# Pacing the GpSimd gather and scatter loop with a filler memset into spare scratch inside X

A Trainium2 kernel in raw Bass, reviewed for correctness before it was run.

## The reference

~~~python
import numpy as np
import jax
import jax.numpy as jnp
def _softmax(x, axis=-1):
    return jax.nn.softmax(x, axis=axis)
def _gelu(x):
    return jax.nn.gelu(x, approximate=True)
def _silu(x):
    return jax.nn.silu(x)
def _sigmoid(x):
    return jax.nn.sigmoid(x)
def _layernorm(x, axis=-1, eps=1e-05):
    m = jnp.mean(x, axis=axis, keepdims=True)
    v = jnp.var(x, axis=axis, keepdims=True)
    return (x - m) / jnp.sqrt(v + eps)
def _scatter_add(tgt, idx, src, axis=0):
    return tgt.at[idx].add(src)
def _segment_sum(src, seg, n):
    return jax.ops.segment_sum(src, seg, n)
kernel_name = 'mk_gnn_preln_d4_gnn_r8_5c6352'
def setup_inputs(seed: int=0):
    np.random.seed(seed)
    _w = jnp.asarray
    def _rec_inputs():
        import jax
        import jax.numpy as jnp
        _gk = jax.random.key(seed)
        x = -0.0001126 + 1 * jax.random.normal(jax.random.fold_in(_gk, 1), (3750, 256), jnp.float32)
        _s = jax.random.randint(jax.random.fold_in(_gk, 2), (30000,), 0, 3750, jnp.int32)
        _d = jax.random.randint(jax.random.fold_in(_gk, 3), (30000,), 0, 3750, jnp.int32)
        _loop = jnp.arange(3750, dtype=jnp.int32)
        src = jnp.concatenate([_s, _d, _loop])
        dst = jnp.concatenate([_d, _s, _loop])
        _o = jnp.argsort(dst, stable=True)
        src = src[_o]
        dst = dst[_o]
        edge_attr_64 = 0.000279952 + 1.00013 * jax.random.normal(jax.random.fold_in(_gk, 13), (63750, 64), jnp.float32)
        edge_type_8 = jax.random.randint(jax.random.fold_in(_gk, 15), (63750,), 0, 8, jnp.int32)
        return (x, src, dst, edge_attr_64, edge_type_8)
    x, src, dst, edge_attr_64, edge_type_8 = _rec_inputs()
    def _L0_gnn_setup():
        import jax, jax.numpy as jnp
        import numpy as np
        N_NODES = 3750
        N_EDGES = 60000
        IN_FEAT = 256
        OUT_FEAT = 256
        N_RELS = 8
        N_HEADS = 4
        HEAD_DIM = OUT_FEAT // N_HEADS
        LEAKY_SLOPE = 0.2
        key = jax.random.key(seed)
        ks = jax.random.split(key, 8)
        inputs = jax.random.normal(ks[0], (N_NODES, IN_FEAT), dtype=jnp.float32)
        conv_weights = jax.random.normal(ks[1], (N_RELS, N_HEADS, IN_FEAT, HEAD_DIM), dtype=jnp.float32) * (1.0 / np.sqrt(IN_FEAT))
        attn_l = jax.random.normal(ks[2], (N_RELS, N_HEADS, HEAD_DIM), dtype=jnp.float32) * 0.1
        attn_r = jax.random.normal(ks[3], (N_RELS, N_HEADS, HEAD_DIM), dtype=jnp.float32) * 0.1
        h_bias = jax.random.normal(ks[4], (OUT_FEAT,), dtype=jnp.float32) * 0.02
        edge_src = jax.random.randint(ks[5], (N_EDGES,), 0, N_NODES, dtype=jnp.int32)
        edge_dst = jax.random.randint(ks[6], (N_EDGES,), 0, N_NODES, dtype=jnp.int32)
        edge_type = jax.random.randint(ks[7], (N_EDGES,), 0, N_RELS, dtype=jnp.int32)
        return {'inputs': inputs, 'conv_weights': conv_weights, 'attn_l': attn_l, 'attn_r': attn_r, 'h_bias': h_bias, 'edge_src': edge_src, 'edge_dst': edge_dst, 'edge_type': edge_type}
    _L0_gnn_all = _L0_gnn_setup()
    _L0_gnn_in = {k: v for k, v in _L0_gnn_all.items() if k in ('conv_weights', 'attn_l', 'attn_r', 'h_bias')}
    del _L0_gnn_all
    def _L1_gnn_setup():
        import jax, jax.numpy as jnp
        import numpy as np
        N_NODES = 12500
        N_EDGES = 400000
        IN_CH = 256
        N_CLUSTERS = 10
        def _gcn_conv(h, W, bias, edge_index, n_nodes):
            h = h @ W
            loop = jnp.arange(n_nodes, dtype=edge_index.dtype)
            src = jnp.concatenate([edge_index[0], loop])
            dst = jnp.concatenate([edge_index[1], loop])
            deg = jax.ops.segment_sum(jnp.ones_like(dst, dtype=h.dtype), dst, num_segments=n_nodes)
            dinv = jnp.where(deg > 0, jax.lax.rsqrt(deg), 0.0)
            norm = dinv[src] * dinv[dst]
            msg = h[src] * norm[:, None]
            out = jax.ops.segment_sum(msg, dst, num_segments=n_nodes)
            return out + bias
        key = jax.random.key(seed)
        k1, k2, k3, k4 = jax.random.split(key, 4)
        x = jax.random.normal(k1, (N_NODES, IN_CH), dtype=jnp.float32)
        edge_index = jax.random.randint(k2, (2, N_EDGES), 0, N_NODES, dtype=jnp.int64)
        batch = jnp.zeros((N_NODES,), dtype=jnp.int64)
        W = jax.random.normal(k3, (IN_CH, N_CLUSTERS), dtype=jnp.float32) * (1.0 / np.sqrt(IN_CH))
        bias = jnp.zeros((N_CLUSTERS,), dtype=jnp.float32)
        cluster_emb = jax.random.normal(k4, (N_CLUSTERS, IN_CH), dtype=jnp.float32) * 0.1
        return {'x': x, 'edge_index': edge_index, 'batch': batch, 'W': W, 'bias': bias, 'cluster_emb': cluster_emb}
    _L1_gnn_all = _L1_gnn_setup()
    _L1_gnn_in = {k: v for k, v in _L1_gnn_all.items() if k in ('W', 'bias', 'cluster_emb')}
    del _L1_gnn_all
    def _L2_gnn_setup():
        import jax, jax.numpy as jnp
        import numpy as np
        N = 12500
        E = 40000
        CIN = 256
        EDIM = 64
        EEMB = 256
        H = 1024
        LN_EPS = 1e-05
        def _ln(x, g, b):
            m = jnp.mean(x, axis=-1, keepdims=True)
            v = jnp.var(x, axis=-1, keepdims=True)
            return (x - m) * jax.lax.rsqrt(v + LN_EPS) * g + b
        key = jax.random.key(seed)
        ks = jax.random.split(key, 16)
        def w(k, i, o):
            return (jax.random.normal(k, (i, o), jnp.float32) / np.sqrt(i)).astype(jnp.float32)
        return {'x': jax.random.normal(ks[0], (N, CIN), jnp.float32), 'edge_index': jax.random.randint(ks[1], (2, E), 0, N, dtype=jnp.int64), 'edge_attr': jax.random.normal(ks[2], (E, EDIM), jnp.float32), 'eps': jnp.float32(0.0), 'ee_w1': w(ks[3], EDIM, EEMB), 'ee_b1': jnp.zeros((EEMB,), jnp.float32), 'ee_w2': w(ks[4], EEMB, CIN), 'ee_b2': jnp.zeros((CIN,), jnp.float32), 'w1': w(ks[5], CIN, H), 'b1': jnp.zeros((H,), jnp.float32), 'g1': jnp.ones((H,), jnp.float32), 'be1': jnp.zeros((H,), jnp.float32), 'w2': w(ks[6], H, H), 'b2': jnp.zeros((H,), jnp.float32), 'g2': jnp.ones((H,), jnp.float32), 'be2': jnp.zeros((H,), jnp.float32), 'w3': w(ks[7], H, CIN), 'b3': jnp.zeros((CIN,), jnp.float32), 'bn_g': jnp.ones((CIN,), jnp.float32), 'bn_b': jnp.zeros((CIN,), jnp.float32)}
    _L2_gnn_all = _L2_gnn_setup()
    _L2_gnn_in = {k: v for k, v in _L2_gnn_all.items() if k in ('eps', 'ee_w1', 'ee_b1', 'ee_w2', 'ee_b2', 'w1', 'b1', 'g1', 'be1', 'w2', 'b2', 'g2', 'be2', 'w3', 'b3', 'bn_g', 'bn_b')}
    del _L2_gnn_all
    def _L3_gnn_setup():
        import jax, jax.numpy as jnp
        import numpy as np
        EPS = 1e-05
        N_NODES = 1250
        N_EDGES = 40000
        D_IN = 256
        D_OUT = 256
        key = jax.random.key(seed)
        k_x, k_e, k_wl, k_bl, k_wr = jax.random.split(key, 5)
        x = jax.random.normal(k_x, (N_NODES, D_IN), dtype=jnp.float32)
        edge_index = jax.random.randint(k_e, (2, N_EDGES), 0, N_NODES, dtype=jnp.int64)
        gamma = jnp.ones((D_IN,), dtype=jnp.float32)
        beta = jnp.zeros((D_IN,), dtype=jnp.float32)
        s = 1.0 / np.sqrt(D_IN)
        W_l = jax.random.uniform(k_wl, (D_OUT, D_IN), dtype=jnp.float32, minval=-s, maxval=s)
        b_l = jax.random.uniform(k_bl, (D_OUT,), dtype=jnp.float32, minval=-s, maxval=s)
        W_r = jax.random.uniform(k_wr, (D_OUT, D_IN), dtype=jnp.float32, minval=-s, maxval=s)
        return {'x': x, 'edge_index': edge_index, 'gamma': gamma, 'beta': beta, 'W_l': W_l, 'b_l': b_l, 'W_r': W_r}
    _L3_gnn_all = _L3_gnn_setup()
    _L3_gnn_in = {k: v for k, v in _L3_gnn_all.items() if k in ('gamma', 'beta', 'W_l', 'b_l', 'W_r')}
    del _L3_gnn_all
    return {'x': x, 'src': src, 'dst': dst, 'edge_attr_64': edge_attr_64, 'edge_type_8': edge_type_8, 'L0_gnn_conv_weights': _L0_gnn_in['conv_weights'], 'L0_gnn_attn_l': _L0_gnn_in['attn_l'], 'L0_gnn_attn_r': _L0_gnn_in['attn_r'], 'L0_gnn_h_bias': _L0_gnn_in['h_bias'], 'L1_gnn_W': _L1_gnn_in['W'], 'L1_gnn_bias': _L1_gnn_in['bias'], 'L1_gnn_cluster_emb': _L1_gnn_in['cluster_emb'], 'L2_gnn_eps': _L2_gnn_in['eps'], 'L2_gnn_ee_w1': _L2_gnn_in['ee_w1'], 'L2_gnn_ee_b1': _L2_gnn_in['ee_b1'], 'L2_gnn_ee_w2': _L2_gnn_in['ee_w2'], 'L2_gnn_ee_b2': _L2_gnn_in['ee_b2'], 'L2_gnn_w1': _L2_gnn_in['w1'], 'L2_gnn_b1': _L2_gnn_in['b1'], 'L2_gnn_g1': _L2_gnn_in['g1'], 'L2_gnn_be1': _L2_gnn_in['be1'], 'L2_gnn_w2': _L2_gnn_in['w2'], 'L2_gnn_b2': _L2_gnn_in['b2'], 'L2_gnn_g2': _L2_gnn_in['g2'], 'L2_gnn_be2': _L2_gnn_in['be2'], 'L2_gnn_w3': _L2_gnn_in['w3'], 'L2_gnn_b3': _L2_gnn_in['b3'], 'L2_gnn_bn_g': _L2_gnn_in['bn_g'], 'L2_gnn_bn_b': _L2_gnn_in['bn_b'], 'L3_gnn_gamma': _L3_gnn_in['gamma'], 'L3_gnn_beta': _L3_gnn_in['beta'], 'L3_gnn_W_l': _L3_gnn_in['W_l'], 'L3_gnn_b_l': _L3_gnn_in['b_l'], 'L3_gnn_W_r': _L3_gnn_in['W_r']}
def reference(x, src, dst, edge_attr_64, edge_type_8, L0_gnn_conv_weights, L0_gnn_attn_l, L0_gnn_attn_r, L0_gnn_h_bias, L1_gnn_W, L1_gnn_bias, L1_gnn_cluster_emb, L2_gnn_eps, L2_gnn_ee_w1, L2_gnn_ee_b1, L2_gnn_ee_w2, L2_gnn_ee_b2, L2_gnn_w1, L2_gnn_b1, L2_gnn_g1, L2_gnn_be1, L2_gnn_w2, L2_gnn_b2, L2_gnn_g2, L2_gnn_be2, L2_gnn_w3, L2_gnn_b3, L2_gnn_bn_g, L2_gnn_bn_b, L3_gnn_gamma, L3_gnn_beta, L3_gnn_W_l, L3_gnn_b_l, L3_gnn_W_r):
    import jax
    import jax.numpy as jnp
    def _L0_gnn_ref(inputs, conv_weights, attn_l, attn_r, h_bias, edge_src, edge_dst, edge_type):
        import jax, jax.numpy as jnp
        import numpy as np
        N_NODES = 3750
        N_EDGES = 60000
        IN_FEAT = 256
        OUT_FEAT = 256
        N_RELS = 8
        N_HEADS = 4
        HEAD_DIM = OUT_FEAT // N_HEADS
        LEAKY_SLOPE = 0.2
        feat_all = jnp.einsum('ni,rhid->rnhd', inputs, conv_weights)
        feat_src_e = feat_all[edge_type, edge_src]
        feat_dst_e = feat_all[edge_type, edge_dst]
        el = jnp.sum(feat_src_e * attn_l[edge_type], axis=-1)
        er = jnp.sum(feat_dst_e * attn_r[edge_type], axis=-1)
        e = jax.nn.leaky_relu(el + er, negative_slope=LEAKY_SLOPE)
        m = jax.ops.segment_max(e, edge_dst, num_segments=N_NODES)
        ex = jnp.exp(e - m[edge_dst])
        denom = jax.ops.segment_sum(ex, edge_dst, num_segments=N_NODES)
        alpha = ex / denom[edge_dst]
        h = jax.ops.segment_sum(alpha[..., None] * feat_src_e, edge_dst, num_segments=N_NODES)
        h = h.reshape(N_NODES, OUT_FEAT) + h_bias
        return h
    def _L1_gnn_ref(x, edge_index, batch, W, bias, cluster_emb):
        import jax, jax.numpy as jnp
        import numpy as np
        N_NODES = 12500
        N_EDGES = 400000
        IN_CH = 256
        N_CLUSTERS = 10
        def _gcn_conv(h, W, bias, edge_index, n_nodes):
            h = h @ W
            loop = jnp.arange(n_nodes, dtype=edge_index.dtype)
            src = jnp.concatenate([edge_index[0], loop])
            dst = jnp.concatenate([edge_index[1], loop])
            deg = jax.ops.segment_sum(jnp.ones_like(dst, dtype=h.dtype), dst, num_segments=n_nodes)
            dinv = jnp.where(deg > 0, jax.lax.rsqrt(deg), 0.0)
            norm = dinv[src] * dinv[dst]
            msg = h[src] * norm[:, None]
            out = jax.ops.segment_sum(msg, dst, num_segments=n_nodes)
            return out + bias
        n_nodes = x.shape[0]
        h = x + jnp.sum(cluster_emb, axis=0)
        logits = _gcn_conv(h, W, bias, edge_index, n_nodes)
        s = jax.nn.softmax(logits, axis=1)
        p = s @ cluster_emb
        return x + p
    def _L2_gnn_ref(x, edge_index, edge_attr, eps, ee_w1, ee_b1, ee_w2, ee_b2, w1, b1, g1, be1, w2, b2, g2, be2, w3, b3, bn_g, bn_b):
        import jax, jax.numpy as jnp
        import numpy as np
        N = 12500
        E = 40000
        CIN = 256
        EDIM = 64
        EEMB = 256
        H = 1024
        LN_EPS = 1e-05
        def _ln(x, g, b):
            m = jnp.mean(x, axis=-1, keepdims=True)
            v = jnp.var(x, axis=-1, keepdims=True)
            return (x - m) * jax.lax.rsqrt(v + LN_EPS) * g + b
        n = x.shape[0]
        sl = jnp.arange(n, dtype=edge_index.dtype)
        ei = jnp.concatenate([edge_index, jnp.stack([sl, sl], axis=0)], axis=1)
        ea = jnp.concatenate([edge_attr, jnp.zeros((n, edge_attr.shape[1]), edge_attr.dtype)], axis=0)
        src, dst = (ei[0], ei[1])
        e = jax.nn.relu(ea @ ee_w1 + ee_b1) @ ee_w2 + ee_b2
        msg = x[src] + e
        agg = jax.ops.segment_sum(msg, dst, num_segments=n)
        h = (1.0 + eps) * x + agg
        h = jax.nn.relu(_ln(h @ w1 + b1, g1, be1))
        h = jax.nn.relu(_ln(h @ w2 + b2, g2, be2))
        y = h @ w3 + b3
        out = x + y
        out = _ln(out, bn_g, bn_b)
        return jax.nn.relu(out)
    def _L3_gnn_ref(x, edge_index, gamma, beta, W_l, b_l, W_r):
        import jax, jax.numpy as jnp
        import numpy as np
        EPS = 1e-05
        N_NODES = 1250
        N_EDGES = 40000
        D_IN = 256
        D_OUT = 256
        mu = jnp.mean(x, axis=-1, keepdims=True)
        var = jnp.mean(jnp.square(x - mu), axis=-1, keepdims=True)
        h = (x - mu) * jax.lax.rsqrt(var + EPS) * gamma + beta
        h = jax.nn.relu(h)
        src, dst = (edge_index[0], edge_index[1])
        n = h.shape[0]
        msg = h[src]
        summed = jax.ops.segment_sum(msg, dst, num_segments=n)
        deg = jax.ops.segment_sum(jnp.ones((src.shape[0],), dtype=h.dtype), dst, num_segments=n)
        agg = summed / jnp.maximum(deg, 1.0)[:, None]
        return agg @ W_l.T + b_l + h @ W_r.T
    edge_index = jnp.stack([src, dst])
    batch0 = jnp.zeros((3750,), jnp.int32)
    h = jnp.maximum(_layernorm(x, axis=-1), 0.0)
    x = x + _L0_gnn_ref(h, L0_gnn_conv_weights, L0_gnn_attn_l, L0_gnn_attn_r, L0_gnn_h_bias, src, dst, edge_type_8)
    h = jnp.maximum(_layernorm(x, axis=-1), 0.0)
    x = x + _L1_gnn_ref(h, edge_index, batch0, L1_gnn_W, L1_gnn_bias, L1_gnn_cluster_emb)
    h = jnp.maximum(_layernorm(x, axis=-1), 0.0)
    x = x + _L2_gnn_ref(h, edge_index, edge_attr_64, L2_gnn_eps, L2_gnn_ee_w1, L2_gnn_ee_b1, L2_gnn_ee_w2, L2_gnn_ee_b2, L2_gnn_w1, L2_gnn_b1, L2_gnn_g1, L2_gnn_be1, L2_gnn_w2, L2_gnn_b2, L2_gnn_g2, L2_gnn_be2, L2_gnn_w3, L2_gnn_b3, L2_gnn_bn_g, L2_gnn_bn_b)
    h = jnp.maximum(_layernorm(x, axis=-1), 0.0)
    x = x + _L3_gnn_ref(h, edge_index, L3_gnn_gamma, L3_gnn_beta, L3_gnn_W_l, L3_gnn_b_l, L3_gnn_W_r)
    return x
_drawn_inputs = setup_inputs
def setup_inputs(seed=0):
    import zlib
    import numpy as np
    out = dict(_drawn_inputs(seed))
    spreads = {'L1_gnn_bias': (0.0, 2.0),
     'L2_gnn_ee_b1': (0.0, 0.468),
     'L2_gnn_ee_b2': (0.0, 0.293),
     'L2_gnn_b1': (0.0, 2.0),
     'L2_gnn_g1': (1.0, 0.2),
     'L2_gnn_be1': (0.0, 0.336),
     'L2_gnn_b2': (0.0, 0.304),
     'L2_gnn_g2': (1.0, 0.2),
     'L2_gnn_be2': (0.0, 0.375),
     'L2_gnn_b3': (0.0, 0.1),
     'L2_gnn_bn_g': (1.0, 0.2),
     'L2_gnn_bn_b': (0.0, 0.1),
     'L3_gnn_gamma': (1.0, 0.2),
     'L3_gnn_beta': (0.0, 0.52)}
    factors = {'L0_gnn_h_bias': 2.868,
     'L1_gnn_W': 7.094,
     'L1_gnn_cluster_emb': 3.139,
     'L3_gnn_b_l': 3.859}
    for name, (base, spread) in spreads.items():
        noise = np.random.default_rng([zlib.crc32(name.encode()), seed]).standard_normal(out[name].shape)
        drawn = base * np.exp(spread * noise) if base else spread * noise
        out[name] = jnp.asarray(drawn.astype(out[name].dtype))
    for name, factor in factors.items():
        out[name] = (out[name] * factor).astype(out[name].dtype)
    return out
~~~

## The kernel before

This version passed the check below.

Parts that the change does not touch are left out, as marked.

~~~python
from contextlib import ExitStack
import concourse.bass as bass
from concourse import mybir
P = 128
F32 = mybir.dt.float32
BF16 = mybir.dt.bfloat16
I32 = mybir.dt.int32
ALU = mybir.AluOpType
ACT = mybir.ActivationFunctionType
AX = mybir.AxisListType.X
DVE = mybir.EngineType.DVE
PE = mybir.EngineType.PE
BIG = 1e30
LN_EPS = 1e-5
class Steps:
    def __init__(self, eng, sem):
        self.eng, self.sem, self.n, self.u, self.per = eng, sem, 0, None, 0
    def __call__(self, ins):
        self.n += 1
        ins.then_inc(self.sem, 1)
        self.eng.wait_ge(self.sem, self.n if self.u is None else self.u * self.per + self.n)
    def enter(self, u, per):
        self.u, self.per, self.first = u, per, self.n
    def leave(self, trips):
        assert self.n - self.first == self.per, (self.n - self.first, self.per)
        self.n, self.u = self.first + trips * self.per, None
def gnn(nc, x, src, dst, edge_attr, edge_type, conv_w, attn_l, attn_r, h_bias, gcn_w, gcn_b, cluster,
        eps, ee_w1, ee_b1, ee_w2, ee_b2, w1, b1, g1, be1, w2, b2, g2, be2, w3, b3, bn_g, bn_b,
        gamma, beta, w_l, b_l, w_r, out):
    N, D = x.shape
    E = src.shape[0]
    R, H, _, DH = conv_w.shape
    RH = R * H
    K = gcn_w.shape[1]
    HID = w1.shape[1]
    ED = edge_attr.shape[1]
    KH = HID // P
    NT = -(-N // P)
    NJ = NT // 2
    NTAIL = N - (NT - 1) * P
    NPAD = NT * P
    LB, LT = 4, 125
    T = LB * LT
    IT = T // 10
    IL = IT // 2
    EFULL = E // P
    ETAIL = E - EFULL * P
    AW = NPAD + 40
    assert D == 2 * P and R * D == 2048 and NT % 2 == 0 and AW >= N + P and T * P >= E and EFULL == T - 2
    RW = D + H
    NB = 20
    NS = T // NB
    HB_ = H * NB
    assert NS * NB == T and R * RW * 2 + 4096 <= 8256
    PAD_DST = 8000.0
    feat_d = nc.dram_tensor("feat_d", (NPAD, R * RW), F32).ap()
    h2_d = nc.dram_tensor("h2_d", (NPAD, D), F32).ap()
    AD = 512 + NPAD
    TR = T - 1
    NE = T // 4
    K3 = 3 * K
    GR = 167
    a_d = nc.dram_tensor("a_d", (NPAD, AD), BF16).ap()
    rel_d = nc.dram_tensor("rel_d", (T * P,), BF16).ap()
    key_d = nc.dram_tensor("key_d", (T * P,), F32).ap()
    xb_d = nc.dram_tensor("xb_d", (NPAD, D), F32).ap()
    with ExitStack() as ctx:
        def sb(name, shape, dt=F32):
            return ctx.enter_context(nc.sbuf_tensor(name, shape, dt))
        def sem(name):
            return ctx.enter_context(nc.semaphore(name))
        PS = ctx.enter_context(nc.psum_tensor("PS", [P, 8, 512], F32))
        X = sb("X", [P, NT, D])
        SUMS = sb("SUMS", [P, 5, AW])
        SL = sb("SL", [P, 10, D])
        OHB = sb("OHB", [P, 1280])
        AL = sb("AL", [P, 2048])
        BG = sb("BG", [P, 15872])
        DREL = sb("DREL", [P, T + 5])
        IDXST = sb("IDXST", [P, T], I32)
        IDXS = sb("IDXS", [P, T], I32)
        BASE = sb("BASE", [1, T], I32)
        VAL = sb("VAL", [P, T], BF16)
        IDENT = sb("IDENT", [P, P])
        IOTA = sb("IOTA", [P, P])
        IOTP = sb("IOTP", [P, 2])
        EPSC = sb("EPSC", [P, 1])
        W1A = sb("W1A", [ED + 1, D])
        EW2 = sb("EW2", [P, 2, D])
        GW = sb("GW", [P, 2, K])
        CE = sb("CE", [K, D])
        CW = sb("CW", [P, K])
        GB = sb("GB", [P, K])
        STAT = sb("STAT", [P, 2, 12])
        XST = sb("XST", [P, NT, 6])
        MV = sb("MV", [P, NT, 2])
        RS = sb("RS", [P, NT])
        NBI = sb("NBI", [P, NT])
        DG = sb("DG", [P, NT])
        COL = sb("COL", [P, 16])
        COL8 = sb("COL8", [P, 4, KH])
        SM = sb("SM", [P, 2, 8])
        YM = sb("YM", [P, 2, 8])
        QC = sb("QC", [LT, 4, LB])
        QI = sb("QI", [LT, 2, LB], I32)
        ONES = sb("ONES", [P, P])
        ACC, HS = SUMS[:, 0:3, :], SUMS[:, 3:5, :]
        AG = SUMS[:, 1:3, :]
        DEG = SUMS[:, 0, :]
        B2C, B1C, CSUM, CB2, SC2 = COL[:, 0:2], COL[:, 2:4], COL[:, 4:6], COL[:, 6:8], COL[:, 8:9]
        ACF = ACC.rearrange("p a n -> p (a n)")
        HSF = HS.rearrange("p a n -> p (a n)")
        XF = X[:, :, :].rearrange("p t n -> p (t n)")
        SLF = SL[:, :, :].rearrange("p a n -> p (a n)")
        WALL = ACF[:, 0:4096].rearrange("p (c n) -> p c n", c=2)
        ATT = ACF[:, 4096:8192].rearrange("p (i n) -> p i n", i=2)
        STAGE = ACF[:, 4096:4096 + 2 * R * RW].rearrange("p (i r n) -> p i r n", i=2, r=R)
        D80 = ACF[0:HB_, 8256:8256 + NS * P].bitcast(I32).rearrange("p (b e) -> p b e", e=P)
        TF, STF = (HSF[0:LT, 5280 + 512 * i:5792 + 512 * i] for i in range(2))
        RELQ = HSF[0:LT, 6304:6560].bitcast(BF16)
        KFR, KBR, JNR = (HSF[0:1, 5280 + 264 * i:5544 + 264 * i].bitcast(BF16)[:, 0:NS * (NB + 1)]
                         .rearrange("o (b k) -> o b k", b=NS) for i in range(3))
        DI, SI, TI = (SLF[0:LT, 512 * i:512 * i + 512].bitcast(I32) for i in range(3))
        DF, SF = (SLF[0:LT, 1536 + 512 * i:2048 + 512 * i] for i in range(2))
        RELF = SLF[0:LT, 0:512]
        TM = HSF[:, 0:T * R].rearrange("p (t r) -> p t r", r=R)
        OHT = HSF[:, 4000:5280].bitcast(BF16).rearrange("p (h q e) -> p h q e", h=2, q=2)
        ELS = HSF[:, 6560:6560 + NT * RH].rearrange("p (t r) -> p t r", r=RH)
        CONT = SLF[0:HB_, 0:1614].bitcast(BF16)[:, 0:NS * (P + 1)].rearrange("p (b e) -> p b e", b=NS)
        HB = SLF[:, 1664:1664 + D]
        EXT = SLF[:, 1920:1920 + 2 * NB * (H + 1)].rearrange("p (i k c) -> p i k c", i=2, k=NB)
        SEL = SLF[0:HB_, 2120:2504].rearrange("p (c n) -> p c n", c=3)
        ET = XF[:, 0:HB_]
        FS, MX, GX = (XF[0:HB_, 128 + P * i:256 + P * i] for i in range(3))
        ARG, EXS = XF[0:HB_, 512:513 + P], XF[0:HB_, 704:705 + P]
        SFR, SBR, KF4, KB4 = (XF[0:1, 896 + 128 * i:896 + 128 * i + H * (NB + 1)] for i in range(4))
        CFB = XF[0:1, 1408:1408 + 2 * HB_].rearrange("o (i n) -> o i n", i=2)
        FOLLOWS, FOLLOWED, JOINS = (XF[0:1, 1600 + 264 * i:1864 + 264 * i].bitcast(BF16)[:, 0:NS * (NB + 1)]
                                    .rearrange("o (b k) -> o b k", b=NS) for i in range(3))
        SOFT_TILES = 10
        H3 = 3 * (H + 1)
        EXW = 65
        EXB = [v.bitcast(BF16) for v in (SLF[:, 1664:1839], BG[:, 15600:15775])]
        EXR = XF[:, 7528:7528 + NB * (H + 1)].rearrange("p (k c) -> p k c", k=NB)
        DEN = OHB[:, 0:NT * (H + 1)].rearrange("p (t c) -> p t c", t=NT)
        RDN = OHB[:, 1024:1024 + NT * H].rearrange("p (t h) -> p t h", h=H)
        CT = 3
        SOON = CT * IT
        CB = 20
        LEAD = 85
        NG = 3
        GT = NT // NG
        HOME_LAG = GT + 3
        KEY, MULT = XF[:, 2560:2560 + T], XF[:, 3060:3060 + T]
        KEYT = HSF[0:LT, 6816:7328]
        SAME = XF[:, 3560:3688].bitcast(BF16).rearrange("p (i n) -> p i n", i=2)
        BROW = OHB[0:1, 320:320 + T]
        RING = BG[:, 0:3 * NB * RW].rearrange("p (i k n) -> p i k n", i=3, k=NB)
        HT = BG[:, 0:2 * NPAD].rearrange("p (c n) -> p c n", c=2)
        SA = BG[:, 2 * NPAD:15872]
        RB = [v.bitcast(BF16).rearrange("p (h e) -> p h e", h=2) for v in (SA[:, 6144:6784], SA[:, 7296:7936])]
        QR = SA[0:1, 6784:6784 + T].bitcast(I32)
        TMP = OHB[:, 0:10 * RH].rearrange("p (h n) -> p h n", h=2)
        ER = SA[:, 2048:2048 + NT * RH]
        ERB = SA[:, 3200:3200 + (NT + 1) * 3 * RH // 2].bitcast(BF16)
        AW_ = SA[:, 3072:3200].rearrange("p (c n) -> p c n", c=2)
        JR, WR, KR, LR = (BG[0:1, 512 * i:512 * i + T + 1] for i in range(4))
        HTR = BG[:, 15360:15872].rearrange("p (i c n) -> p i c n", i=2, c=2)
        HT1 = BG[:, 0:NT * D].rearrange("p (i c n) -> p i c n", i=NT, c=2)
        CSR = AL[:, D:2 * D].rearrange("p (c n) -> p c n", c=2)
        OH = OHB[:, :].rearrange("p (k n) -> p k n", k=10)
        OHBF = OHB[:, :].bitcast(BF16).rearrange("p (k n two) -> p k n two", k=10, two=2)
        EA = [XF[:, 3688 + 256 * i:3944 + 256 * i].rearrange("p (k n) -> p k n", k=4) for i in range(3)]
        EAT = [XF[0:ED + 1, 4456 + 512 * i:4968 + 512 * i].rearrange("p (k n) -> p k n", k=4) for i in range(2)]
        HM = [XF[:, 5480 + 1024 * i:6504 + 1024 * i].rearrange("p (k n) -> p k n", k=4) for i in range(2)]
        FIRST = BG[0:LT, 3584:3584 + LB * NPAD // 2].bitcast(BF16).rearrange("p (b n) -> p b n", b=LB)
        OWN, OWNR = (BG[0:LT, 11264 + LB * K * i:11264 + LB * K * (i + 1)].rearrange("p (b k) -> p b k", b=LB)
                     for i in range(2))
        OWN3 = BG[0:LT, 11344:11344 + LB * K3 // 2].bitcast(BF16).rearrange("p (b a k) -> p b a k", b=LB, a=3)
        TILE0 = BG[0:LT, 11404:11404 + NT]
        ZOWN = BG[:, 11464:11464 + NT * K].rearrange("p (t k) -> p t k", k=K)
        YS = BG[:, 12300:12300 + NT * K3 // 2].bitcast(BF16).rearrange("p (t a k) -> p t a k", a=3, k=K)
        Y = BG[:, 12800:12800 + NT * K].rearrange("p (t k) -> p t k", k=K)
        Z = BG[:, 13100:13100 + NT * K].rearrange("p (t k) -> p t k", k=K)
        ZM = BG[:, 13400:13400 + NT]
        W1S = BG[:, 0:2048].rearrange("p (c n) -> p c n", c=2)
        BR = [BG[:, 2048:3072], BG[:, 3072:4096]]
        B3R, GNR, BNR = (BG[:, 4096 + D * i:4096 + D * (i + 1)] for i in range(3))
        W2S = BG[:, 4864:13056].rearrange("p (c n) -> p c n", c=KH)
        W3S = BG[:, 13056:15104].rearrange("p (c n) -> p c n", c=KH)
        STRS = [SLF[0:K, 0:20 * P], BG[0:K, 10240:10240 + 10 * P]]
        ZR = AL[:, :].rearrange("p (i n) -> p i n", i=2)
        H1T = SLF[:, 0:2048].rearrange("p (i c n) -> p i c n", i=2, c=KH)
        HIN = OHB[:, 0:512].rearrange("p (i c n) -> p i c n", i=2, c=2)
        H2R = OHB[:, 512:1024].rearrange("p (i n) -> p i n", i=2)
        WRAW = AG[:, 1, 0:1024].rearrange("p (w o n) -> p w o n", w=2, o=2)
        WLR = AG[:, 1, 1024:2048].rearrange("p (w c n) -> p w c n", w=2, c=2)
        BLR = AG[:, 1, 2048:2304]
        GMR, BTR = BG[:, 15104:15360], OHB[:, 1024:1280]
        HR = SLF[:, 2048:2560].rearrange("p (i n) -> p i n", i=2)
        PART = [HS[:, 0, 0:NPAD].bitcast(BF16), HS[:, 1, 0:NPAD].bitcast(BF16), AG[:, 0, 0:NPAD].bitcast(BF16)]
        ZRO = SA[:, 0:AD // 4].bitcast(BF16)
        KEY0, TCOL, MULT0 = SA[:, 1088:1088 + T], SA[:, 4688:4688 + T], SA[:, 5188:5188 + T]
        KEYR = SLF[:, 0:2 * CT * P].rearrange("p (i k n) -> p i k n", i=2, k=CT)
        SAME0 = SLF[:, 2 * CT * P:5 * CT * P // 2].bitcast(BF16).rearrange("p (k n) -> p k n", k=CT)
        IDENTB = IOTA[:, 0:P // 2].bitcast(BF16)
        SG = BG[:, 0:2 * NPAD].rearrange("p (c n) -> p c n", c=2)
        VB = OHB[:, 0:1024].rearrange("p (c n) -> p c n", c=2)
        VBK = OHB[0:K3, 0:512]
        REST = OHB[:, :].rearrange("p (t n) -> p t n", t=5)
        SPLIT3 = BG[:, 2048:13568].bitcast(BF16).rearrange("p (t a n) -> p t a n", t=NT, a=3)
        def slots(*places):
            return [v[:, o:o + 512].bitcast(BF16) for v, o in places]
        AR = [slots(*((BG, 512 * k) for k in range(7))),
              slots(*((AL, 512 * k) for k in range(4)), *((BG, 13568 + 512 * k) for k in range(3))),
              slots(*((SUMS[:, 2, :], 2304 + 512 * k) for k in range(2)), *((AL, 512 * k) for k in range(4)),
                    (SUMS[:, 2, :], 3328))]
        NR = 7
        GROUPS = [(1024 * g, min(1024, 512 + N - 1024 * g)) for g in range(-(-AD // 1024))]
        S = {}
        def s(name):
            if name not in S:
                S[name] = sem(name)
            return S[name]
        PSF = PS[:, :, :].rearrange("p a n -> p (a n)")
        SUM_AT = [PSF[:, 1024 * i + P:1024 * i + 6 * P] for i in range(3)]
        KEY_AT = [PSF[:, 1024 * i:1024 * i + P] for i in range(3)]
        a_set = [sem(f"a_set{k}") for k in range(4)]
        rows_in = [sem(f"rows_in{k}") for k in range(3)]
        PE_MARKS = {n: i + 1 for i, n in enumerate((
            "cw_ps", "base_ps", "f0_den", "n1_ps", "own_tp", "f1_tp", "w3_ps"))}
        DVE_MARKS = {n: i + 1 for i, n in enumerate((
            "relq_ready", "prep_ready", "aw_ready", "er_parts", "base_row", "er_all",
            "gat_start", "edge_start", "loop_done", "dg_in", "y_ready", "own_ready", "z_shift",
            "z_soft"))}
        PS_E = PS[0:HB_, 7, 0:P]
        PS_FIRST, PS_LAST = (PS[0:1, 7, 256 + i * H * (NB + 1):256 + (i + 1) * H * (NB + 1)] for i in range(2))
        PS_EX = PS[:, 7, 424:424 + HB_]
        PS_RESC = PS[:, 7, 504:507]
        PS_CARRY = PS[0:HB_, 7, 508:510]
        EDGE_TURN, EDGE_HIDDEN = PS[:, 6, 0:2 * P], PS[:, 6, :]
        PS_DEN = PS[:, 2, 0:NT * H3]
        PS_SUMS1 = [PS[:, i, 0:D] for i in range(2)]
        PS_ROW1 = [PS[:, 3 + i, 0:D] for i in range(2)]
        PS_LOGIT = PS[:, 5, 0:NT * K]
        PS_CB2 = PS[:, 6, 0:2]
        def adj(p, g, t):
            return (p * len(GROUPS) + g) * NT + t
        def adjacency_here(eng, p, g, t):
            n = adj(p, g, t)
            eng.wait_ge(s(f"a_in{n % NR}"), 16 * (n // NR + 1))
            return AR[p][n % NR]
        def mine(eng, ins, name, value):
            ins.then_inc(s(name), 1)
            eng.wait_ge(s(name), value)
        def pairs(eng, step=None, per=0):
            assert NJ % 3 == 0
            first = step.n if step else 0
            with eng.Fori(0, NJ // 3) as w:
                for b in range(3):
                    if step:
                        step.enter(3 * w + b, per)
                    yield 3 * w + b
                    if step:
                        assert step.n - first == per
                        step.n = first
            if step:
                step.n, step.u = first + NJ * per, None
        def counted_at(n):
            b, k = n // NB, n % NB
            c = SOON + CB * b + k * CB // NB
            new = (k + 1) * CB // NB > k * CB // NB
            return c if new and c < T else None
        def ring(t):
            return SL[:, t % 10, :]
# ... lines 276 to 342 left out
                    sp.wait_ge(s("ea_used"), v - 2)
                n = min(4, EFULL - 4 * v)
                load(EA[v % 3][:, 0:n, :], edge_attr[4 * v * P:(4 * v + n) * P, :].rearrange("(k p) f -> p k f", p=P),
                     f"ea_in{v % 3}")
                if n < 4:
                    load(EA[v % 3][0:ETAIL, n, :], edge_attr[EFULL * P:E, :], f"ea_in{v % 3}")
            def x_back(t0, t1, name):
                load(X[:, t0:t1, :], xb_d[t0 * P:t1 * P, :].rearrange("(t p) d -> p t d", p=P), name)
            sp.wait_ge(s("ex_ps"), NS)
            x_back(0, SOFT_TILES, "x_back0")
            sp.wait_ge(s("dve_mark"), DVE_MARKS["loop_done"])
            x_back(SOFT_TILES, NT, "x_back1")
            def adjacency(p, g, t):
                n, (c0, w) = adj(p, g, t), GROUPS[g]
                if n >= NR:
                    sp.wait_ge(s("a_used"), n - NR + 1)
                load(AR[p][n % NR][:, 0:w], a_d[t * P:(t + 1) * P, c0:c0 + w], f"a_in{n % NR}")
            def adjacency_from(p, first, last):
                for g in range(len(GROUPS)):
                    for t in range(NT):
                        if first <= g * NT + t < last:
                            adjacency(p, g, t)
            every = len(GROUPS) * NT
            for k in range(4):
                sp.wait_ge(a_set[k], 16 * len(range(k, TR, 4)))
            sp.wait_ge(s("dve_mark"), DVE_MARKS["y_ready"])
            adjacency_from(0, 0, every)
            adjacency_from(1, 0, NR)
            sp.wait_ge(s("a_used"), every)
            load(W1S, w1.rearrange("(c p) n -> p c n", p=P), "mlp_in")
            for q in range(NT // 5):
                adjacency_from(1, max(NR, 5 * q - 5), 5 * q)
                sp.wait_ge(s("n2_hr"), 5 * q + 5)
                k = 5 * q % 10
                load(h2_d[5 * q * P:5 * (q + 1) * P, :].rearrange("(t p) d -> p t d", p=P),
                     SL[:, k:k + 5, :], f"h2_out{q % 2}")
            adjacency_from(1, NT - 5, every - NT)
            def w2_rows(c):
                load(W2S[:, c, :], w2[c * P:(c + 1) * P, :], "mlp_late")
            for t in range(NT):
                adjacency(1, len(GROUPS) - 1, t)
                if t == 8 + NR - 1:
                    for v, a in ((BR[0], b1), (BR[1], b2), (B3R, b3), (GNR, bn_g), (BNR, bn_b), (GMR, gamma), (BTR, beta)):
                        load(v, row(a, P), "mlp_bias")
                for c, used in enumerate((10, 13, 16, 18, 21)):
                    if t == used + NR - 1:
                        w2_rows(c)
            for c, used in ((5, 24), (6, 26), (7, 29)):
                sp.wait_ge(s("a_used"), 2 * every - NT + used)
                w2_rows(c)
            sp.wait_ge(s("a_used"), 2 * every)
            sp.wait_ge(s("mlp_in"), 16)
            load(W3S, w3.rearrange("(c p) n -> p c n", p=P), "mlp_in")
            for i in range(2):
                sp.wait_ge(s(f"h2_out{i}"), 16 * 3)
            for j in pairs(sp):
                for i in range(2):
                    sp.wait_ge(s(f"h2r_free{i}"), j + 1)
                    load(H2R[:, i, :], rows(h2_d, 2 * j + i), f"h2r_in{i}")
            for w, a in ((0, w_l), (1, w_r)):
                load(WRAW[:, w, :, :], a.rearrange("(o p) n -> p o n", p=P), "l3_in")
            load(BLR, row(b_l, P), "l3_in")
            assert {adj(2, 0, t) % NR for t in range(3)} == {0, 1, NR - 1}
            adjacency_from(2, 0, 3)
            for i in range(2):
                sp.wait_ge(s(f"m_y{i}"), NJ)
            adjacency_from(2, 3, every)
            for q in range(NT // 5):
                sp.wait_ge(s("o_ready"), 5 * q + 5)
                n = 5 if q < NT // 5 - 1 else 4
                load(out[5 * q * P:(5 * q + n) * P, :].rearrange("(t p) d -> p t d", p=P), X[:, 5 * q:5 * q + n, :], "out")
            load(out[(NT - 1) * P:N, :], X[0:NTAIL, NT - 1, :], "out")
            sp.wait_ge(s("out"), 16 * (NT // 5 + 1))
            for i in range(2):
                sp.wait_ge(s(f"stage_out{i}"), 16 * NJ)
        @block.gpsimd
        def _(pool):
            step = Steps(pool, s("pool_steps"))
            step(pool.memset(IDENT[:, :], 0.0))
            pool.affine_select(out=IDENT[:, :], in_=IDENT[:, :], compare_op=ALU.not_equal, fill=1.0, base=0,
                               pattern=[[-1, P]], channel_multiplier=1).then_inc(s("const_ready"), 1)
            pool.iota(IOTA[:, :], pattern=[[1, P]], base=0, channel_multiplier=0,
                      allow_small_or_imprecise_dtypes=True).then_inc(s("const_ready"), 1)
            pool.iota(IOTP[:, :], pattern=[[P, 2]], base=0, channel_multiplier=1,
                      allow_small_or_imprecise_dtypes=True).then_inc(s("const_ready"), 1)
            step(pool.memset(ZRO, 0.0))
            pool.iota(TCOL, pattern=[[1, T]], base=0, channel_multiplier=0,
                      allow_small_or_imprecise_dtypes=True).then_inc(s("zero_ready"), 1)
            pool.wait_ge(s("norm_scale"), 1)
            for t in range(NT):
                pool.dma_start(rows(a_d, t).rearrange("p (a n) -> p a n", a=2),
                               bc(ZRO.unsqueeze(1), [P, 2, AD // 2])).then_inc(s("a_zero"), 16)
            pool.wait_ge(s("n0_tp"), NT)
            step(pool.memset(SEL, 0.0))
            for a in range(3):
                step(pool.affine_select(out=SEL[:, 0, :], in_=SEL[:, 0, :], compare_op=ALU.not_equal, fill=1.0,
                                        base=NB * (a * (H + 1) + 1), pattern=[[-NB, P]], channel_multiplier=1))
            for c in range(2):
                v = SEL[:, 1 + c, :].rearrange("p (h n) -> p h n", h=2)
                step(pool.affine_select(out=v, in_=v, compare_op=ALU.not_equal, fill=1.0, base=-2 * NB * c,
                                        pattern=[[-NB, 2], [0, DH]], channel_multiplier=1))
            pool.memset(EXT, 1.0).then_inc(s("sel_ready"), 1)
            def scatter(t):
                pool.indirect_dma_start(
                    a_d.rearrange("n (w o) -> (n w) o", o=1), bass.IndirectOffsetOnAxis(ap=IDXS[:, t:t + 1], axis=0),
                    VAL[:, t:t + 1], None,
                ).then_inc(a_set[t % 4], 16)
            def gather(t):
                if t >= 3 * NB:
                    pool.wait_ge(s("agg_ps"), t - 3 * NB + 1 + 20)
                pool.indirect_dma_start(
                    RING[:, t // NB % 3, t % NB, :], None, feat_d.rearrange("n (r d) -> (n r) d", r=R),
                    bass.IndirectOffsetOnAxis(ap=IDXST[:, t:t + 1], axis=0),
                ).then_inc(rows_in[t // NB % 3], 16)
            pool.wait_ge(s("x_biased"), 1)
            pool.dma_start(xb_d.rearrange("(t p) d -> p t d", p=P), X[:, :, :]).then_inc(s("x_out"), 16)
            pool.wait_ge(s("a_zero"), 16 * NT)
            for t in range(SOON):
                if t % CT == 0:
                    pool.wait_ge(s("val_ready"), t // CT + 3)
                scatter(t)
            pool.wait_ge(s("dve_mark"), DVE_MARKS["er_all"])
            pool.wait_ge(s("idx_ready"), 2)
            for i in range(2):
                pool.wait_ge(s(f"stage_out{i}"), 16 * NJ)
            def scatter_late(n):
                if (n - SOON) % CB == 0:
                    pool.wait_ge(s("val_batch"), (n - SOON) // CB + 1)
                scatter(n)
            counted = SOON
            for t in range(T):
                gather(t)
                if t >= LEAD and (t - LEAD + 1) * 1 // 2 > (t - LEAD) * 1 // 2:
                    scatter_late(counted)
                    counted += 1
            for i, n in enumerate(range(counted, TR)):
                pool.wait_ge(s("agg_ps"), 20 + min(T - 3 * NB + 2 + i, T))
                scatter_late(n)
            pool.wait_ge(s("l3_d"), 7 * (NJ - 1) + 1)
            pool.memset(SG, 0.0).then_inc(s("acc_zero"), 1)
        @block.scalar
        def _(act):
            step = Steps(act, s("act_steps"))
            def rstd(l):
                act.wait_ge(s("norm_stats"), l + 1)
                act.activation(RS[:, :], MV[:, :, 1], ACT.Sqrt, bias=EPSC[:, 0:1]).then_inc(s("norm_sqrt"), 1)
                act.wait_ge(s("norm_scale"), l + 1)
            def norm_row(l, t):
                act.activation(ring(t), X[:, t, :], ACT.Relu, scale=RS[:, t:t + 1],
                               bias=NBI[:, t:t + 1]).then_inc(s(f"n{l}_hr"), 1)
            rstd(0)
            for t in range(NT):
                if t >= 10:
                    act.wait_ge(s("n0_tp"), t - 9)
                norm_row(0, t)
            act.wait_ge(s("small_in"), 16 * 15)
            act.activation(B1C, B1C, ACT.Relu).then_inc(s("b1_relu"), 1)
            act.wait_ge(s("elr_done"), 2 * 4)
            for t in range(NT):
                i = t % 2
                if t >= 2:
                    act.wait_ge(s(f"stage_out{i}"), 16 * (t // 2))
                act.activation(STAGE[:, i, :, D:RW], ELS[:, t, :].rearrange("p (r h) -> p r h", r=R),
                               ACT.Copy).then_inc(s("tab_el"), 1)
                for q in range(4):
                    act.wait_ge(s("tab_ps"), 4 * t + q + 1)
                    act.activation(STAGE[:, i, 2 * q:2 * q + 2, 0:D], PS[:, 4 + q, :].rearrange("p (r n) -> p r n", r=2),
                                   ACT.Copy).then_inc(s("tab_free"), 1)
                act.wait_ge(s("tab_free"), 4 * t + 8)
                act.wait_ge(s("tab_el"), t + 1)
                act.dma_start(rows(feat_d, t), STAGE[:, i, :, :].rearrange("p r n -> p (r n)")).then_inc(s(f"stage_out{i}"), 16)
            for i in range(2):
                act.wait_ge(s(f"stage_out{i}"), 16 * NJ)
            act.wait_ge(s("cont_ready"), 1)
            act.activation(SUMS[:, :, :].rearrange("p a n -> p (a n)"), bc(EPSC[:, 0:1], [P, 5 * AW]), ACT.Copy,
                           scale=0.0).then_inc(s("acc_zero"), 1)
            def soft_exp(b):
                act.wait_ge(s("e_shift"), b + 1)
                act.activation(EXS, ARG, ACT.Exp).then_inc(s("e_exp"), 1)
            def soft_take(b):
                act.wait_ge(s("ex_ps"), b + 1)
                act.activation(EXT[:, b % 2, :, 1:H + 1].rearrange("p k h -> p h k"),
                               PS_EX.rearrange("p (h k) -> p h k", h=H), ACT.Copy).then_inc(s("ex_sb"), 1)
            def edge_turned(v):
                act.wait_ge(s("ea_used"), v + 1)
                if v >= 2:
                    act.wait_ge(s("hid_ps"), 2 * (v - 1))
                turned = EDGE_TURN.rearrange("p (k n) -> p k n", k=2)
                act.activation(EAT[v % 2][0:ED, 0::2, :], turned[0:ED, :, :], ACT.Copy).then_inc(s("ea_t"), 1)
                act.activation(EAT[v % 2][0:ED, 1::2, :], turned[ED:2 * ED, :, :], ACT.Copy).then_inc(s("ea_t"), 1)
            def edge_relu(v, q):
                act.wait_ge(s("hid_ps"), 2 * v + q + 1)
                if v >= 2 and q == 0:
                    act.wait_ge(s("agg_ps"), 20 + 4 * (v - 1))
                act.activation(HM[v % 2][:, 2 * q:2 * q + 2, :], EDGE_HIDDEN.rearrange("p (k n) -> p k n", k=2),
                               ACT.Relu).then_inc(s("hid_ready"), 1)
            act.wait_ge(s("sel_ready"), 1)
            act.wait_ge(s("x_out"), 16)
            edge_turned(0)
            edge_turned(1)
            for q in range(2):
                edge_relu(0, q)
            soft_exp(0)
            soft_take(0)
            for b in range(NS):
                act.wait_ge(s("ex_sb"), b + 1)
                for k in range(NB):
                    v = (NB * b + k) // 4
                    if b + 1 < NS and k == 12:
                        soft_exp(b + 1)
                    for q in range(H):
                        m = RING[:, b % 3, k, q * DH:(q + 1) * DH]
                        last = act.activation(m, m, ACT.Copy, scale=EXT[:, b % 2, k, 1 + q:2 + q])
                    last.then_inc(s("msg_ready"), 1)
                    if k % 4 == 0 and v >= 1:
                        edge_relu(v, 1)
                    if k % 4 == 2 and v + 1 < NE:
                        edge_relu(v + 1, 0)
                    if k % 4 == 3 and v + 2 < NE:
                        edge_turned(v + 2)
                    if b + 1 < NS and k == 16:
                        soft_take(b + 1)
            def row_in(t):
                act.wait_ge(s("n1_tp"), t + 1)
                act.activation(HT1[:, t, :, :], PS_ROW1[t % 2].rearrange("p (c n) -> p c n", c=2),
                               ACT.Copy).then_inc(s("n1_ht"), 1)
            act.wait_ge(s("dve_mark"), DVE_MARKS["dg_in"])
            act.activation(DG[:, :], DG[:, :], ACT.Sqrt, bias=1.0).then_inc(s("dg_sqrt"), 1)
            for g in range(NG):
                v = slice(GT * g, GT * (g + 1))
                act.wait_ge(s("norm_stats"), g + 2)
                act.activation(RS[:, v], MV[:, v, 1], ACT.Sqrt, bias=EPSC[:, 0:1]).then_inc(s("norm_sqrt"), 1)
                act.wait_ge(s("norm_scale"), g + 2)
                for t in range(GT * g, GT * (g + 1)):
                    if t >= 10:
                        act.wait_ge(s("n1_used"), t - 9)
                        act.wait_ge(s("n1_tp"), t - 9)
                    norm_row(1, t)
                    if t >= GT * g + 2:
                        row_in(t - 2)
                for t in range(GT * (g + 1) - 2, GT * (g + 1)):
                    row_in(t)
            for c in range(8):
                act.wait_ge(s("deg_ps"), c + 1)
                n = min(512, AW - 512 * c)
                act.activation(DEG[:, 512 * c:512 * c + n], PS[:, 4 + c % 4, 0:n], ACT.Copy).then_inc(s("deg_sb"), 1)
            act.wait_ge(s("dve_mark"), DVE_MARKS["z_shift"])
            act.activation(Z, Z, ACT.Exp).then_inc(s("z_exp"), 1)
            act.wait_ge(s("dve_mark"), DVE_MARKS["z_soft"])
            for q in range(-(-NT // 4)):
                n = min(4, NT - 4 * q)
                act.wait_ge(s("g1_tp"), q + 1)
                act.activation(STRS[q // 5][:, (q % 5) * 4 * P:((q % 5) * 4 + n) * P], PS[0:K, q % 4, 0:n * P],
                               ACT.Copy).then_inc(s("g1_st"), 1)
            def split_cast(out, in_, name, n):
                act.wait_ge(s(name), n)
                act.activation(out, in_, ACT.Copy).then_inc(s("split"), 1)
            rstd(NG + 1)
            for q in range(NT // 5):
                v = slice(5 * q, 5 * q + 5)
                for t in range(5 * q, 5 * q + 5):
                    if t >= 10:
                        act.wait_ge(s("n2_tp"), t - 9)
                        if t % 5 == 0:
                            act.wait_ge(s(f"h2_out{q % 2}"), 16 * (q // 2))
                            act.wait_ge(s("rest"), 2 * (q - 2) + 1)
                    norm_row(2, t)
                k = 5 * q % 10
                split_cast(SPLIT3[:, v, 0, :], SL[:, k:k + 5, :], "n2_hr", 5 * q + 5)
                for part in (1, 2):
                    split_cast(SPLIT3[:, v, part, :], REST, "rest", 2 * q + part)
# ... lines 614 to 695 left out
        def _(pe):
# ... lines 697 to 852 left out
            SOFT_PE = {4: soft_turn, 7: soft_ends, 10: soft_carry, 14: soft_back}
# ... lines 854 to 942 left out
            NQ = -(-NT // 4)
# ... lines 944 to 1087 left out
        def _(dve):
# ... lines 1089 to 1316 left out
            SOFT_DVE = {2: soft_in, 4: soft_local, 7: soft_rows, 10: soft_shift, 18: soft_split}
# ... lines 1318 to 1640 left out
_INS = ['x', 'src', 'dst', 'edge_attr_64', 'edge_type_8', 'L0_gnn_conv_weights', 'L0_gnn_attn_l', 'L0_gnn_attn_r',
# ... lines 1642 to 1645 left out
_OUTS = [((3750, 256), 'float32')]
def kernel(**inputs):
# ... lines 1648 to 1653 left out
    for name in _INS:
        a = _np.ascontiguousarray(inputs[name]).reshape(_np.shape(inputs[name]) or (1,))
        arrays[f"in_{name}_dram"] = a
        args.append(nc.dram_tensor(f"in_{name}_dram", a.shape, _mybir.dt.from_np(a.dtype), kind="ExternalInput").ap())
    for i, (shape, dtype) in enumerate(_OUTS):
        dt = _mybir.dt.from_np(_np.dtype(dtype))
        args.append(nc.dram_tensor(f"out_{i}_dram", shape, dt, kind="ExternalOutput").ap())
# ... lines 1661 to 1665 left out
~~~

## The change

The GpSimd queue issues the edge-row gathers and, from tile 85 on, one late adjacency scatter for every second gather. The change puts a short memset after each of those scatters, so that the queue pauses between bursts of descriptor generation. The memset writes zeros to `BREATH`, a block on partitions 32 to 63 of X. X is parked in `xb_d` during this phase, and the softmax scratch in those columns uses partition 0 only.

~~~diff
--- before.py
+++ after.py
@@ -136,8 +136,9 @@
         SFR, SBR, KF4, KB4 = (XF[0:1, 896 + 128 * i:896 + 128 * i + H * (NB + 1)] for i in range(4))
         CFB = XF[0:1, 1408:1408 + 2 * HB_].rearrange("o (i n) -> o i n", i=2)
         FOLLOWS, FOLLOWED, JOINS = (XF[0:1, 1600 + 264 * i:1864 + 264 * i].bitcast(BF16)[:, 0:NS * (NB + 1)]
                                     .rearrange("o (b k) -> o b k", b=NS) for i in range(3))
+        BREATH = XF[32:64, 896:1536]
         SOFT_TILES = 10
         H3 = 3 * (H + 1)
         EXW = 65
         EXB = [v.bitcast(BF16) for v in (SLF[:, 1664:1839], BG[:, 15600:15775])]
@@ -474,8 +475,9 @@
                 gather(t)
                 if t >= LEAD and (t - LEAD + 1) * 1 // 2 > (t - LEAD) * 1 // 2:
                     scatter_late(counted)
                     counted += 1
+                    pool.memset(BREATH, 0.0)
             for i, n in enumerate(range(counted, TR)):
                 pool.wait_ge(s("agg_ps"), 20 + min(T - 3 * NB + 2 + i, T))
                 scatter_late(n)
             pool.wait_ge(s("l3_d"), 7 * (NJ - 1) + 1)
~~~

## The check

The check is the build for the chip, then a run in the instruction-level simulator with its race detector on. The run must end, and the outputs must be finite and agree with the reference within bounds. The ways it can end:

A. it passes
B. a data race: two accesses to the same memory (SBUF, PSUM or DRAM) that nothing orders, a PSUM bank conflict among them
C. a semaphore race: a wait that different increments can meet, or an increment or clear that is not ordered with a wait and can change what the wait sees
D. deadlock or hang: instructions wait on each other for ever, whether the build finds the cycle, the simulator stops, or the run times out
E. NaN or inf turns up in an output or on the way
F. wrong values: finite, but they differ from the reference by more than the check allows
G. a read of memory that was never written or still holds another tile's data, or an access out of bounds
H. the build refuses the kernel: no space, an operand or instruction that the hardware rules do not allow, or a check of the builder such as low-precision accumulation
I. the chip stops the program with an error

## The review, before the run

**Sizes.** NT = 30, T = 500, NB = 20, NS = 25, SOON = 150. The memset runs at even t from 86 to 498, which is 207 times, beside scatters 150 to 356. No semaphore count changes, because the memset has no `then_inc`.

**Overlap with scratch views, safe.** `BREATH = XF[32:64, 896:1536]`.
- `SFR, SBR, KF4, KB4` and `CFB` use those columns on partition 0 only.
- `ET`, `FS`, `MX`, `GX`, `ARG` and `EXS` end at column 833.
- `FOLLOWS` starts at 1600, `KEY` at 2560, and EA, EAT, HM and EXR lie above 3688.

**Saving X before the first memset, safe.** The DMA to `xb_d` increments `x_out`. ACT waits with `act.wait_ge(s("x_out"), 16)` before any message. Gather 86 waits for `agg_ps` >= 86 - 60 + 1 + 20 = 47, so 27 tiles are already aggregated from messages ACT made after that wait. The read of X is therefore ordered before the first memset.

**Restoring X, the doubtful place.** SP runs `sp.wait_ge(s("ex_ps"), NS)` and then `x_back(0, SOFT_TILES, "x_back0")`. That writes tiles 0 to 9, columns 0 to 2559 on all partitions, so it covers BREATH. Something must order all 207 memsets before this write.

In time the order looks comfortable. The last memset follows gather 498 and stands before gather 499 in the Pool program. Softmax batch 24 needs rows 480 to 499, so `ex_ps` = 25 cannot come before gather 499 lands. Zeros landing on restored X are therefore unlikely, and the numbers would probably be right.

As an ordering by semaphores, the chain has a gap at its first link. The memset's completion is never signalled. The next Pool compute instruction with an increment is `pool.memset(SG, 0.0).then_inc(s("acc_zero"), 1)`, far too late. Gather 499's increment of `rows_in` reports that DMA's data, not the memset's write.

The Trainium skill's page "GPSIMD Engine Reference" says that completion gates only what waits on the instruction's semaphore and does not hold back the next Pool instruction. The waits in the loop do not help: `agg_ps` and `val_batch` say nothing about the memset.

The rest of the kernel treats program order as insufficient. `step(pool.memset(ZRO, 0.0))` waits for its own increment before the Pool DMA that reads ZRO. ACT waits on its own `tab_el` and `tab_free` before `act.dma_start`. Unsignalled ACT writes, such as the first three head multiplies, are covered by a later compute increment on the same engine, `last.then_inc(s("msg_ready"), 1)`. The new memset has no such cover before x_back0.

**Memset against memset.** Consecutive memsets write the same bytes with no wait on the earlier one. One engine writes them in order with the same value, so the data is harmless. A detector that wants a semaphore for same-engine pairs could report this pair even earlier.

**Second restore, safe.** `x_back1` starts at column 2560 and does not touch BREATH.

**Deadlock.** The memset waits on nothing and delays Pool by roughly half a microsecond each time. Gather waits depend on `agg_ps`, which lags by three batches as before, so no cycle appears.

**Legality and numerics.** It is an fp32 memset to SBUF on 32 partitions starting at 32, in bounds (X has 7680 columns), with no PSUM operand. Zeros are finite and no softmax view reads them.

**Least trust:** the unsignalled `pool.memset(BREATH, 0.0)` against the x_back0 DMA. It passes only if the detector counts Pool program order into a later Pool DMA as completion of the memset.

A 0.34, B 0.58, C 0.01, D 0.01, E 0.01, F 0.02, G 0.01, H 0.02, I 0.00

Forecast: B

## The result

The version failed with a data race.

~~~text
RaceCondition: Single-core race (core 0)
WRITE(X) without proper synchronization with prior op WRITE(X) which is Pool instruction #288, but this WRITE is only synchronized with Pool instructions through #48.
Prior Instruction I-2326 :  PL Memset out=[dt.float32@X_set+246656:[[7680, 32], [1, 640]]] mode=Const constant=0 
Current Instruction I-2338 :  PL Memset out=[dt.float32@X_set+246656:[[7680, 32], [1, 640]]] mode=Const constant=0 
~~~

## The repair

A later version passed the same check. Against the failing version:

~~~diff
--- before.py
+++ after.py
@@ -470,19 +470,19 @@
                 if (n - SOON) % CB == 0:
                     pool.wait_ge(s("val_batch"), (n - SOON) // CB + 1)
                 scatter(n)
             counted = SOON
             for t in range(T):
                 gather(t)
                 if t >= LEAD and (t - LEAD + 1) * 1 // 2 > (t - LEAD) * 1 // 2:
                     scatter_late(counted)
                     counted += 1
-                    pool.memset(BREATH, 0.0)
+                    step(pool.memset(BREATH, 0.0))
             for i, n in enumerate(range(counted, TR)):
                 pool.wait_ge(s("agg_ps"), 20 + min(T - 3 * NB + 2 + i, T))
                 scatter_late(n)
             pool.wait_ge(s("l3_d"), 7 * (NJ - 1) + 1)
             pool.memset(SG, 0.0).then_inc(s("acc_zero"), 1)
         @block.scalar
         def _(act):
             step = Steps(act, s("act_steps"))
             def rstd(l):
~~~

## Why

The fault is the added line `pool.memset(BREATH, 0.0)`. It has no increment, sits in a loop, and writes the same bytes on every execution.

The tool names two such memsets as prior and current, both at `X_set+246656:[[7680, 32], [1, 640]]`. That offset is 32 * 7680 + 896 = 246656, the start of `BREATH = XF[32:64, 896:1536]`.

**Which memset is the prior one.** The guard `t >= LEAD and (t - LEAD + 1) * 1 // 2 > (t - LEAD) * 1 // 2` first holds at t = 86 and next at t = 88. In Pool program order, from just after `pool.memset(EXT, 1.0).then_inc(s("sel_ready"), 1)` up to and including the memset at t = 86, there are:
- 1 DMA of X to `xb_d`;
- 150 early scatters;
- 87 gathers, t = 0 to 86;
- 1 late scatter;
- the memset itself.

The sum is 240, and 288 - 48 = 240. So #48 fits the EXT memset and #288 fits the first BREATH memset. The current instruction is then presumably the one at t = 88.

EXT is the last Pool compute instruction with an increment before the loop, and ACT waits for it with `act.wait_ge(s("sel_ready"), 1)`. That completion plausibly reaches Pool again through `agg_ps`; the PE side of this chain is left out above.

**Why nothing orders the two memsets.** Between them Pool waits for `agg_ps` >= 48 at t = 87 and >= 49 at t = 88. These values concern tiles gathered long before the memset at t = 86. The `val_batch` wait is taken for scatter 150 at t = 86 and is skipped for scatter 151 at t = 88. The first memset signals nothing and no later Pool compute instruction with an increment stands between the two, so no wait between them can show that it completed. Program order on Pool is all that is left, and the detector does not accept that.

**A second unordered pair is likely, but not run.** `x_back(0, SOFT_TILES, "x_back0")` writes columns 0 to 2559 of X, which include BREATH. SP issues it after `sp.wait_ge(s("ex_ps"), NS)`, and the memsets feed no semaphore on that path. The completion of a Pool DMA issued after a memset that Pool has neither waited for nor drained does not report that memset's write. The run stopped at the earlier pair, so no message shows whether the detector would have refused this one.

**The repair.** The only changed line is `step(pool.memset(BREATH, 0.0))`. `Steps.__call__` adds 1 to `pool_steps` on completion and makes Pool wait for the running count. The GpSimd block makes 8 step calls before the loop, and 207 memsets follow at t = 86, 88, ..., 498. The waits are therefore for 9 up to 215, and each is met by its own memset.

Every memset is thus finished before the next gather is issued, and so before the next memset. The last one, at t = 498, is finished before gather 499 is issued. The last softmax batch needs that gather, so the restore of X follows it as well.

This is a real ordering by completion, not a way of hiding the access from the check. The address, size and count of the memsets are unchanged, so the placement of BREATH, its bounds and the save to `xb_d` were not the fault. The later version passes with all of them as they were.

**Not settled.** The path by which the detector credits Pool through #48 is inferred from the count. Only the difference of 240 matches the printed code: counted from the top of the GpSimd block, the EXT memset is the 43rd instruction, so five more would have to stand before the block. Whether the pause helps speed is not shown.

## On a chip

The reported pair would probably do no harm: both memsets write zeros to the same bytes, and the skill page "GPSIMD Engine Reference" has each core work on its own 16 partitions and start the next instruction after finishing its share of the last. The same page says completion gates only what waits on the semaphore, so the restore of X over BREATH was formally unprotected too; by the code a whole softmax batch lies between the last memset and that write, so damage there looks unlikely. Neither was run on a chip.

## The review in hindsight

The letter was right. The deciding step was to see that "The memset's completion is never signalled" and that no wait in the Pool loop speaks about it.

The weight lay on the wrong pair. The tool stopped at memset against memset. The review mentioned that pair as something that "could report this pair even earlier", after calling the data harmless, and gave least trust to the x_back0 DMA.

Its closing condition names a need of the x_back0 pair and is not enough for the version to pass: "It passes only if the detector counts Pool program order into a later Pool DMA as completion of the memset". Even under that rule the waits between the memset at t = 86 and the one at t = 88 are `agg_ps` >= 48 and >= 49, and neither covers the memset at t = 86. Working out those two values would have put the memset pair first.

The code also gave a hint. Before the loop, successive Pool writes to SEL are each wrapped in `step(...)`, which waits for one write before the next overlapping write. Against that habit, 207 bare rewrites of one block should have raised the chance of B further.

## What to carry to other kernels

When a compute instruction off TensorE is added inside a loop and writes a fixed buffer, check it first against its own next execution: look for an increment on it or on a later compute instruction of its engine and, before that next execution, a wait that this increment feeds, or for an explicit drain. With the race detector on, program order on one engine did not order two overlapping GpSimd writes, even with identical values. A later DMA from the same queue reports its own data, so check also that the write's own completion reaches, through waits, whatever other queue reuses the bytes.
